# A change to a kernel

A Trainium2 kernel in Tile for eight cores. Each change is traced through the code before it is run; then its result is given, and at the end why.

## The inputs

From the reference program:

~~~python
kernel_name = 'mk_recurrent_d1_jaxref_r8_bebc3c'
~~~

The reference program's inputs, by name, type and shape, before any split over the cores:

~~~text
L0_attn_x: bfloat16 [16, 512, 128]
L0_attn_norm_gamma: bfloat16 [128]
L0_attn_norm_beta: bfloat16 [128]
L0_attn_in_w: bfloat16 [128, 512]
L0_attn_in_b: bfloat16 [512]
L0_attn_dw_w: bfloat16 [256, 7]
L0_attn_dw_b: bfloat16 [256]
L0_attn_log_decay: bfloat16 [256]
L0_attn_mix_w: bfloat16 [256, 256]
L0_attn_mix_b: bfloat16 [256]
L0_attn_out_w: bfloat16 [256, 128]
L0_attn_out_b: bfloat16 [128]
L0_ffn_Wr: bfloat16 [128, 8]
L0_ffn_Wg: bfloat16 [8, 128, 512]
L0_ffn_Wu: bfloat16 [8, 128, 512]
L0_ffn_Wd: bfloat16 [8, 512, 128]
~~~

## The kernel

This version passes the check below.

~~~python
import concourse.bass as bass
import concourse.tile as tile
from concourse import mybir
from concourse.libnrt import get_dma_mask_from_physical, logical_to_physical_core_id, PhysicalAddress
from concourse.masks import make_identity, make_upper_triangular
F32 = mybir.dt.float32
BF = mybir.dt.bfloat16
I32 = mybir.dt.int32
ACT = mybir.ActivationFunctionType
OP = mybir.AluOpType
AX = mybir.AxisListType
ET = mybir.EngineType
NE, HID, T, KC = 8, 512, 512, 7
CAP = 104
EPS = 1e-5
DSCALE = float(1.0 / (12.0 ** 0.5))
LAT = {"PE": 197, "ACT": 170, "DVE": 180, "POOL": 170}
SELF = {"PE": 0, "ACT": 120, "DVE": 127, "POOL": 105}
AHEAD = 120
LAG0 = 6
OVD = 5
class Task:
    def __init__(self, name, eng, dur, deps, fn, due, acq, rel):
        self.name, self.eng, self.dur, self.deps, self.fn = name, eng, dur, deps, fn
        self.due, self.acq, self.rel = due, acq, rel
        self.start = self.end = None
class Plan:
    def __init__(self, clocks, banks):
        self.clk, self.tasks, self.B = dict(clocks), {}, {}
        self.free = {b: 0 for b in banks}
        self.own, self.held = {}, {}
    def add(self, name, eng, dur, deps, fn, due, acq=None, rel=()):
        self.tasks[name] = Task(name, eng, dur, [d for d in deps if d], fn, due, acq, rel)
    def ready(self, x):
        r = 0
        for d in x.deps:
            y = self.tasks[d]
            if y.end is None:
                return None
            r = max(r, y.end + (SELF[y.eng] if y.eng == x.eng else LAT.get(y.eng, 0)))
        if x.acq:
            key, n, cls, cap = x.acq
            if self.held.get(cls, 0) + n > cap or len(self.free) < n:
                return None
            r = max(r, sorted(self.free.values())[n - 1])
        return r
    def solve(self):
        left = list(self.tasks.values())
        order = []
        while left:
            best = None
            cand = {}
            for x in left:
                r = self.ready(x)
                if r is None:
                    continue
                e = max(self.clk.values()) if x.eng == "ALL" else self.clk[x.eng]
                cand.setdefault(x.eng, []).append((max(r, e), x))
            for eng, c in cand.items():
                s0 = min(s for s, _ in c)
                s, x = min(((s, x) for s, x in c if s <= s0 + AHEAD), key=lambda v: (v[1].due, v[0]))
                if best is None or s < best[0]:
                    best = (s, x)
            s, x = best
            x.start, x.end = s, s + x.dur
            if x.eng == "ALL":
                for k in self.clk:
                    self.clk[k] = x.end
            else:
                self.clk[x.eng] = x.end
            if x.acq:
                key, n, cls, _ = x.acq
                bs = sorted(self.free, key=lambda b: (self.free[b], b))[:n]
                for b in bs:
                    del self.free[b]
                self.own[key] = (bs, cls)
                self.B[key] = bs
                self.held[cls] = self.held.get(cls, 0) + n
            for key in x.rel:
                bs, cls = self.own.pop(key)
                self.held[cls] -= len(bs)
                for b in bs:
                    self.free[b] = x.end + LAT.get(x.eng, 0)
            left.remove(x)
            order.append(x)
        order.sort(key=lambda x: x.start)
        return order
def input_shard_spec():
    return {"L0_attn_x": (("core_a", "core_b", "hbm"), None, None)}
def kernel(tc, ins, outs):
    groups = [list(range(8))]
    with (
        tc.sbuf_pool(name="const", bufs=1) as cp,
        tc.sbuf_pool(name="work", bufs=3) as kp,
        tc.psum_pool(name="ps", bufs=1) as pp,
    ):
        recv = cp.tile([128, 16, 512], BF, name="recv")
        with tc.collective(replica_groups=groups, sems=4, shared_outs=[recv[:]]) as cc:
            Kern(tc, ins, outs[0], cc, recv, cp, kp, pp).run()
class Kern:
    def __init__(self, tc, ins, out, cc, recv, cp, kp, pp):
        self.tc, self.nc, self.ins, self.out = tc, tc.nc, ins, out
        self.cc, self.recv, self.cp, self.kp, self.pp = cc, recv, cp, kp, pp
    def t(self, shape, dt, name):
        return self.cp.tile(shape, dt, name=name)
    def bank(self, i):
        return self.PS[:, i, :]
    def bankb(self, i):
        return self.PS[:, i, :].bitcast(BF)[:, 0:512].rearrange("p (n c) -> p n c", n=4)
    def load(self):
        nc, ins, t = self.nc, self.ins, self.t
        S, D = nc.scalar, nc.sync
        self.X = t([128, 8, 128], BF, "X")
        for s in range(2):
            (D if s == 0 else S).dma_start(out=self.X[:, 4 * s : 4 * s + 4, :], in_=ins["L0_attn_x"][s].rearrange("(p n) c -> p n c", n=4))
        def vec(nm, k, eng):
            v = t([128, k], BF, "v_" + nm)
            eng.dma_start(out=v[:], in_=ins["L0_attn_" + nm][:].rearrange("(k p) -> p k", p=128))
            return v
        self.inw = t([128, 512], BF, "inw")
        D.dma_start(out=self.inw[:], in_=ins["L0_attn_in_w"][:, :])
        self.dww = t([128, 2, KC], BF, "dww")
        S.dma_start(out=self.dww[:], in_=ins["L0_attn_dw_w"][:, :].rearrange("(m p) k -> p m k", p=128))
        self.wr = t([128, NE], BF, "wr")
        S.dma_start(out=self.wr[:], in_=ins["L0_ffn_Wr"][:, :])
        self.gam = vec("norm_gamma", 1, D)
        self.bet = vec("norm_beta", 1, D)
        self.inb = vec("in_b", 4, D)
        self.ldc = vec("log_decay", 2, D)
        self.mxw = t([128, 2, 256], BF, "mxw")
        D.dma_start(out=self.mxw[:], in_=ins["L0_attn_mix_w"][:, :].rearrange("(m p) k -> p m k", p=128))
        self.dwb = vec("dw_b", 2, D)
        self.mxb = vec("mix_b", 2, D)
        self.ouw = t([128, 2, 128], BF, "ouw")
        D.dma_start(out=self.ouw[:], in_=ins["L0_attn_out_w"][:, :].rearrange("(m p) k -> p m k", p=128))
        self.oub = t([128, 128], BF, "oub")
        D.dma_start(out=self.oub[:], in_=ins["L0_attn_out_b"][:].partition_broadcast(128))
        self.wg, self.wu, self.wd = [], [], []
        for e in range(NE):
            a, b, d = t([128, HID], BF, f"wg{e}"), t([128, HID], BF, f"wu{e}"), t([128, 4, 128], BF, f"wd{e}")
            D.dma_start(out=a[:], in_=ins["L0_ffn_Wg"][e])
            D.dma_start(out=b[:], in_=ins["L0_ffn_Wu"][e])
            D.dma_start(out=d[:], in_=ins["L0_ffn_Wd"][e].rearrange("(p k) c -> p k c", k=4))
            self.wg.append(a)
            self.wu.append(b)
            self.wd.append(d)
    def consts(self):
        nc, t = self.nc, self.t
        G, V, S = nc.gpsimd, nc.vector, nc.scalar
        self.PS = self.pp.tile([128, 8, 512], F32, name="PS")
        self.zer = t([128, 512], BF, "zer")
        V.memset(self.zer[:], 0.0)
        wm = t([128, 1], F32, "wm")
        V.memset(wm[:], 0.0)
        S.activation(wm[:], wm[:], ACT.Silu)
        self.ones = t([128, 128], BF, "ones")
        V.memset(self.ones[:], 1.0)
        self.ident = t([128, 128], BF, "ident")
        make_identity(nc, self.ident[:])
        self.tie = t([128, NE], F32, "tie")
        G.iota(self.tie[:], [[-1, NE]], base=NE, channel_multiplier=0, allow_small_or_imprecise_dtypes=True)
        self.ltri = t([128, 128], BF, "ltri")
        make_upper_triangular(nc, self.ltri[:], 1.0, diag=False)
        self.iota = t([128, CAP, NE], BF, "iota")
        G.iota(self.iota[:], [[1, CAP], [0, NE]], base=1, channel_multiplier=0, allow_small_or_imprecise_dtypes=True)
        self.accD = t([128, 8, 128], BF, "accD")
        self.st = t([128, 8, 6], F32, "st")
        self.mv = t([128, 8, 2], F32, "mv")
        self.rr = t([128, 2, 8], F32, "rr")
        self.nmr = t([128, 8], F32, "nmr")
        self.xn1 = t([128, 8, 128], BF, "xn1")
        self.xn2 = t([128, 8, 128], BF, "xn2")
        self.xT = t([128, 8, 128], BF, "xT")
        self.sr = t([128, 8, 128], BF, "sr")
        self.xo = t([128, 8, 128], BF, "xo")
        self.G = t([128, 8, CAP, NE], BF, "G")
        self.Gw = t([128, 8, NE, CAP], BF, "Gw")
        self.GT = t([CAP, NE, 8, 128], BF, "GT")
        self.vb = [t([128, 2, T + 8], BF, f"vb{s}") for s in range(2)]
        for s in range(2):
            V.memset(self.vb[s][:, :, 0:8], 0.0)
        self.diag = t([128, 2, KC, 128], BF, "diag")
        self.dwf = t([128, 2, KC], F32, "dwf")
        self.dec = t([128, 2], F32, "dec")
        self.thd = t([128, 2], F32, "thd")
        self.cbias = t([128, 2], F32, "cbias")
        self.inws = t([128, 512], BF, "inws")
        self.ub = t([128, 4], F32, "ub")
        self.ubh = t([128, 2], F32, "ubh")
        self.cs = t([128, NE], F32, "cs")
        self.ouwh = t([128, 2, 128], BF, "ouwh")
    def stats(self, s):
        V = self.nc.vector
        r = range(4 * s, 4 * s + 4)
        return [lambda n=n: V.bn_stats(self.st[:, n, :], self.X[:, n, :]) for n in r] + [
            lambda n=n: V.bn_aggr(self.mv[:, n, :], self.st[:, n, :]) for n in r]
    def rstd(self, s):
        V, t = self.nc.vector, self.t
        a = slice(4 * s, 4 * s + 4)
        var = self.mv[:, a, 1]
        ve, y, w = (t([128, 2, 4], F32, f"{k}{s}") for k in ("ve", "ynr", "wnr"))
        L = [
            lambda: V.tensor_scalar(ve[:, 0, :], var, EPS, None, OP.add),
            lambda: V.tensor_scalar(ve[:, 1, :], var, 1.0 + EPS, EPS * EPS, OP.mult, OP.add),
            lambda: V.tensor_scalar(y[:].bitcast(I32), ve[:].bitcast(I32), -0.5, 1596981241.0, OP.mult, OP.add),
        ]
        for it, (ca, cb) in enumerate(((-0.703952253, 1.681914091), (-0.5, 1.5))):
            o = self.rr[:, :, a] if it == 1 else y[:]
            L += [
                lambda ca=ca: V.scalar_tensor_tensor(w[:], y[:], ca, y[:], OP.mult, OP.mult),
                lambda: V.tensor_tensor(w[:], w[:], ve[:], OP.mult),
                lambda cb=cb, o=o: V.scalar_tensor_tensor(o, w[:], cb, y[:], OP.add, OP.mult),
            ]
        return L
    def norm2(self, s):
        V = self.nc.vector
        return [lambda n=n: V.tensor_scalar(self.xn2[:, n, :], self.X[:, n, :], self.mv[:, n, 0:1], self.rr[:, 1, n : n + 1], OP.subtract, OP.mult)
                for n in range(4 * s, 4 * s + 4)]
    def nmr_(self, s):
        a = slice(4 * s, 4 * s + 4)
        self.nc.vector.scalar_tensor_tensor(self.nmr[:, a], self.mv[:, a, 0], -1.0, self.rr[:, 0, a], OP.mult, OP.mult)
    def norm1(self, n):
        self.nc.scalar.activation(self.xn1[:, n, :], self.X[:, n, :], ACT.Identity, bias=self.nmr[:, n : n + 1], scale=self.rr[:, 0, n : n + 1])
    def resid(self, s):
        a = slice(4 * s, 4 * s + 4)
        self.nc.gpsimd.tensor_tensor(self.xo[:, a, :], self.xn1[:, a, :], self.oub[:].unsqueeze(1).to_broadcast([128, 4, 128]), OP.add)
    def raw_t(self, s):
        S, P = self.nc.scalar, self.nc.tensor
        px = self.bankb(s)
        for n in range(4):
            P.transpose(px[:, n, :], self.X[:, 4 * s + n, :], self.ident[:])
        S.copy(self.xT[:, 4 * s : 4 * s + 4, :], px)
    def prep(self):
        V, S, P = self.nc.vector, self.nc.scalar, self.nc.tensor
        ps = self.bank(7)
        for j in range(4):
            P.matmul(ps[:, j : j + 1], self.inw[:, j * 128 : (j + 1) * 128], self.bet[:, 0:1], start=True, stop=True)
        P.matmul(ps[:, 8 : 8 + NE], self.ones[:], self.wr[:], start=True, stop=True)
        S.activation(self.thd[:], self.ldc[:], ACT.Tanh, scale=0.5)
        L = [
            lambda: V.tensor_tensor(self.ub[:], ps[:, 0:4], self.inb[:], OP.add),
            lambda: V.tensor_copy(self.cs[:], ps[:, 8 : 8 + NE]),
            lambda: V.tensor_scalar(self.ubh[:], self.ub[:, 0:2], 0.5, None, OP.mult),
            lambda: V.tensor_scalar(self.dec[:], self.thd[:], 0.5, 0.5, OP.mult, OP.add),
        ]
        return L
    def diags(self, m, eng):
        if eng is self.nc.scalar:
            return [lambda k=k: eng.activation(self.diag[:, m, k, :], self.ident[:], ACT.Identity, scale=self.dwf[:, m, k : k + 1]) for k in range(KC)]
        return [lambda k=k: eng.tensor_scalar(self.diag[:, m, k, :], self.ident[:], self.dwf[:, m, k : k + 1], None, OP.mult) for k in range(KC)]
    def logits(self, s):
        P = self.nc.tensor
        self.plg = self.bank(7)[:, 64:128]
        for n in range(4 * s, 4 * s + 4):
            P.matmul(self.plg[:, n * NE : n * NE + NE], self.xT[:, n, :], self.wr[:], start=True, stop=True)
    def route_tiles(self):
        t = self.t
        sh = self.sh = [128, 8, NE]
        for k in ("lg", "lg2", "eq", "o1", "o2"):
            setattr(self, k, t(sh, F32, k))
        self.A = t(sh, BF, "A")
        self.m1, self.m2, self.q = t([128, 8], F32, "m1"), t([128, 8], F32, "m2"), t([128, 8], F32, "q")
    def route(self, s):
        V = self.nc.vector
        a = slice(4 * s, 4 * s + 4)
        sh = [128, 4, NE]
        tb = self.tie[:].unsqueeze(1).to_broadcast(sh)
        lg, lg2, eq, q = self.lg[:, a, :], self.lg2[:, a, :], self.eq[:, a, :], self.q[:, a]
        def first_max(src, m, oh):
            return [
                lambda: V.tensor_reduce(m, src, AX.X, OP.max),
                lambda: V.tensor_tensor(eq, src, m.unsqueeze(2).to_broadcast(sh), OP.is_equal),
                lambda: V.tensor_tensor(eq, eq, tb, OP.mult),
                lambda: V.tensor_reduce(q, eq, AX.X, OP.max),
                lambda: V.tensor_tensor(oh, tb, q.unsqueeze(2).to_broadcast(sh), OP.is_equal),
            ]
        o1, o2 = self.o1[:, a, :], self.o2[:, a, :]
        return ([
            lambda: V.tensor_tensor(lg, self.mv[:, a, 0].unsqueeze(2).to_broadcast(sh), self.cs[:].unsqueeze(1).to_broadcast(sh), OP.mult),
            lambda: V.tensor_tensor(lg, self.b(f"lg{s}")[:, 0:32].rearrange("p (n e) -> p n e", e=NE), lg, OP.subtract),
        ] + first_max(lg, self.m1[:, a], o1)
            + [lambda: V.scalar_tensor_tensor(lg2, o1, -3.0e38, lg, OP.mult, OP.add)]
            + first_max(lg2, self.m2[:, a], o2)
            + [lambda: V.tensor_tensor(self.A[:, a, :], o1, o2, OP.add)])
    def place_tiles(self):
        self.pm = self.t(self.sh, BF, "pm")
        self.cw = self.t(self.sh, BF, "cw")
        self.cmx = self.t([128, 2], F32, "cmx")
        self.flag = self.t([1, 1], I32, "flag")
    def onehot(self, n):
        V = self.nc.vector
        V.tensor_tensor(self.G[:, n], self.iota[:], self.pm[:, n, :].unsqueeze(1).to_broadcast([128, CAP, NE]), OP.is_equal)
    def wonehot(self, n):
        self.nc.gpsimd.tensor_tensor(self.Gw[:, n], self.G[:, n].rearrange("p j e -> p e j"), self.cw[:, n, :].unsqueeze(2).to_broadcast([128, NE, CAP]), OP.mult)
    def overflow(self, bk):
        tc, nc, t, ins = self.tc, self.nc, self.t, self.ins
        V, S, P, D, G = nc.vector, nc.scalar, nc.tensor, nc.sync, nc.gpsimd
        fv = nc.values_load(self.flag[0:1, 0:1], min_val=0, max_val=1,
                            skip_runtime_bounds_check_because="a comparison writes 0 or 1")
        cwo = t([128, 8, NE], F32, "cwo")
        cwe = t([128, 8], F32, "cwe")
        x1T = t([128, 2, 4, 128], BF, "x1T")
        acc = t([128, 8, 128], F32, "accf")
        hh = t([128, 4, T], BF, "hh")
        sl = t([128, T], BF, "slo")
        a, b, d = t([128, HID], BF, "wgo"), t([128, HID], BF, "wuo"), t([128, 4, 128], BF, "wdo")
        with tc.If(fv > 0, preferred_fallthrough_block=False):
            V.scalar_tensor_tensor(cwo[:], self.pm[:], float(CAP), self.cw[:], OP.is_gt, OP.mult)
            V.memset(acc[:], 0.0)
            for s in range(2):
                p1 = self.bankb(bk[2])
                for n in range(4):
                    P.transpose(p1[:, n, :], self.xn1[:, 4 * s + n, :], self.ident[:])
                V.tensor_copy(x1T[:, s], p1)
            with tc.For_i(0, NE) as e:
                D.dma_start(out=a[:], in_=ins["L0_ffn_Wg"][bass.ds(e, 1)].rearrange("o c h -> c (o h)"))
                D.dma_start(out=b[:], in_=ins["L0_ffn_Wu"][bass.ds(e, 1)].rearrange("o c h -> c (o h)"))
                D.dma_start(out=d[:], in_=ins["L0_ffn_Wd"][bass.ds(e, 1)].rearrange("o (p k) c -> p (o k) c", k=4))
                V.tensor_copy(cwe[:], cwo[:, :, bass.ds(e, 1)].rearrange("p n o -> p (n o)"))
                for s in range(2):
                    xr = x1T[:, s].rearrange("c n p -> c (n p)")
                    for k in range(4):
                        pg, pu = self.bank(bk[0]), self.bank(bk[1])
                        P.matmul(pg[:], a[:, k:HID:4], xr, start=True, stop=True)
                        P.matmul(pu[:], b[:, k:HID:4], xr, start=True, stop=True)
                        S.activation(sl[:], pg[:], ACT.Silu)
                        V.tensor_tensor(hh[:, k, :], pu[:], sl[:], OP.mult)
                    pe = self.bank(bk[2])
                    for n in range(4):
                        for k in range(4):
                            P.matmul(pe[:, n * 128 : n * 128 + 128], hh[:, k, n * 128 : n * 128 + 128], d[:, k, :], start=(k == 0), stop=(k == 3))
                    for n in range(4):
                        q = 4 * s + n
                        V.scalar_tensor_tensor(acc[:, q, :], pe[:, n * 128 : n * 128 + 128], cwe[:, q : q + 1], acc[:, q, :], OP.mult, OP.add)
            V.tensor_copy(self.accD[:], acc[:])
    def send(self, o, n0, n1, idx, last):
        tc, nc, cc, recv, out = self.tc, self.nc, self.cc, self.recv, self.out
        s, a, b = n0 // 4, n0 % 4, (n1 - 1) % 4 + 1
        eng = [ET.Pool, ET.SP] + ([ET.Activation] if last else [])
        for arm in tc.SwitchCoreId(eng):
            me = arm.logical % 8
            base = arm.logical - me
            phys0 = logical_to_physical_core_id(base, arm.node_id_4)
            if me:
                p0 = PhysicalAddress.from_phys(phys0 % 128, node_id=arm.node_id_4)
                cc.remote_dma(
                    recv[:, 2 * me + s, a * 128 : b * 128],
                    o[:].rearrange("p n c -> p (n c)"),
                    remote_sem=cc.sems[idx],
                    pid=p0.pnc,
                    routing_id=p0.rid,
                    dma_engine_mask=get_dma_mask_from_physical(int(arm) % 128, phys0 % 128),
                )
            else:
                ov = out[:, :, :].rearrange("q (p n) c -> p q n c", n=4)
                nc.sync.dma_start(out=ov[:, s, a:b, :], in_=o[:])
                if idx == 0:
                    cc.wait_entry_barrier(synchronizes=[recv[:]])
                inc = 0
                for r in range(1, 8):
                    pr = logical_to_physical_core_id(base + r, arm.node_id_4) % 128
                    inc += bin(get_dma_mask_from_physical(pr, phys0 % 128)).count("1")
                cc.wait_inc(cc.sems[idx], inc, acquire=[recv[:]])
                for eng, r0, r1 in ((nc.sync, 1, 5), (nc.scalar if last else nc.sync, 5, 8)):
                    eng.dma_start(
                        out=ov[:, 2 * r0 + s : 2 * r1 + s - 1 : 2, a:b, :],
                        in_=recv[:, 2 * r0 + s : 2 * r1 + s - 1 : 2, a * 128 : b * 128].rearrange("p q (n c) -> p q n c", c=128))
    def run(self):
        with self.tc.manual_schedule(engines={ET.PE, ET.Activation, ET.DVE, ET.Pool}):
            self.go()
    def warm(self, n):
        for _ in range(n):
            self.nc.tensor.matmul(self.bank(3), self.zer[:, 0:128], self.zer[:], start=True, stop=True)
    def go(self):
        V, G, S, P = self.nc.vector, self.nc.gpsimd, self.nc.scalar, self.nc.tensor
        def each(L):
            for f in L:
                f()
        self.load()
        self.consts()
        self.route_tiles()
        self.place_tiles()
        self.plg = {}
        self.warm(8)
        G.tensor_copy(self.dwf[:], self.dww[:])
        G.memset(self.accD[:], 0.0)
        gamf = self.t([128, 1], F32, "gamf")
        S.copy(gamf[:], self.gam[:])
        S.activation(self.inws[:], self.inw[:], ACT.Identity, scale=gamf[:, 0:1])
        each(self.stats(0))
        self.raw_t(0)
        self.raw_t(1)
        pre = self.prep()
        each(self.rstd(0))
        each(self.norm2(0))
        each(pre)
        self.nmr_(0)
        self.warm(2)
        self.p = Plan({"PE": 14490, "ACT": 14320, "DVE": 15250, "POOL": 12900},
                      {0: 14400, 1: 14400, 2: 0, 3: 14490, 4: 0, 5: 0, 6: 0, 7: 15250})
        self.front()
        self.experts()
        for x in self.p.solve():
            x.fn()
        self.send(self.o[3], 6, 8, 3, True)
    def b(self, key, i=0):
        return self.bank(self.p.B[key][i])
    def bb(self, key):
        return self.bankb(self.p.B[key][0])
    def front(self):
        V, G, S, P = self.nc.vector, self.nc.gpsimd, self.nc.scalar, self.nc.tensor
        t, add = self.t, self.p.add
        def one(key):
            return (key, 1, "T", 8 if key[:2] in self.early else 2)
        self.early = {"t0", "v0", "g0", "c0", "lg", "po", "t1", "v1", "g1"}
        def chain(pre, eng, durs, fns, deps, due):
            prev = deps
            for k, (d, f) in enumerate(zip(durs, fns)):
                add(f"{pre}.{k}", eng, d, prev, f, due + 0.001 * k)
                prev = [f"{pre}.{k}"]
            return prev[0]
        xnT = [t([128, T], BF, f"xnT{s}") for s in range(2)]
        tg = [t([128, 2, T], BF, f"tg{s}") for s in range(2)]
        gv = [t([128, 2, T], BF, f"gv{s}") for s in range(2)]
        sc = [t([128, 2, T], BF, f"sc{s}") for s in range(2)]
        def tr(s):
            for n in range(4):
                P.transpose(self.bb(f"t{s}")[:, n, :], self.xn2[:, 4 * s + n, :], self.ident[:])
        def trc(s):
            S.copy(xnT[s][:].rearrange("c (p n) -> c p n", n=4), self.bb(f"t{s}").rearrange("c n p -> c p n"))
        def proj(key, col, s):
            P.matmul(self.b(key), self.inws[:, col : col + 128], xnT[s][:], start=True, stop=True)
        def lgt(s):
            self.plg[s] = self.b(f"lg{s}")
            for j in range(4):
                P.matmul(self.plg[s][:, j * NE : j * NE + NE], self.xT[:, 4 * s + j, :], self.wr[:], start=True, stop=True)
        def conv(s, m, k0, k1):
            for k in range(k0, k1):
                P.matmul(self.b(f"c{s}{m}"), self.diag[:, m, k, :], self.vb[s][:, m, 2 + k : 2 + k + T], start=(k == 0), stop=False)
        def mixin(s, m):
            for q in range(2):
                P.matmul(self.b(f"c{s}{m}"), self.mxw[:, q, m * 128 : m * 128 + 128], sc[s][:, q, :], start=False, stop=(q == 1))
        def scan(s, m, h):
            w = T // 2
            c = slice(h * w, h * w + w)
            init = sc[s][:, m, w - 1 : w] if h else 0.0
            V.tensor_tensor_scan(sc[s][:, m, c], self.dec[:, m : m + 1].to_broadcast([128, w]), self.vb[s][:, m, 8 + h * w : 8 + h * w + w], init, OP.mult, OP.add)
        def gate(s, m):
            V.scalar_tensor_tensor(gv[s][:, m, :], self.b(f"c{s}{m}"), self.cbias[:, m : m + 1], tg[s][:, m, :], OP.add, OP.mult)
        def yres(s):
            P.matmul(self.b(f"y{s}"), self.ident[:], self.xo[:, 4 * s : 4 * s + 4, :].rearrange("p n c -> p (n c)"), start=True, stop=False)
        def ymm(s):
            for n in range(4):
                for m in range(2):
                    P.matmul(self.b(f"y{s}")[:, n * 128 : n * 128 + 128], gv[s][:, m, n:T:4], self.ouwh[:, m, :], start=False, stop=(n == 3 and m == 1))
        def yev(s):
            S.copy(self.sr[:, 4 * s : 4 * s + 4, :], self.b(f"y{s}").rearrange("p (n c) -> p n c", n=4))
        def pos(s):
            A = self.A[:, 4 * s : 4 * s + 4, :]
            bk = self.b(f"po{s}")
            posv = bk[:, 0:32].rearrange("p (n e) -> p n e", e=NE)
            cntv = bk[:, 32:48].rearrange("p (n e) -> p n e", e=NE)
            P.matmul(bk[:, 0:32], self.ltri[:], A.rearrange("p n e -> p (n e)"), start=True, stop=False)
            P.matmul(posv[:, 1::2, :], self.ones[:], A[:, 0::2, :], start=False, stop=True)
            P.matmul(cntv, self.ones[:], A[:, 0::2, :], start=True, stop=False)
            P.matmul(cntv, self.ones[:], A[:, 1::2, :], start=False, stop=True)
        def pmf(s):
            a = slice(4 * s, 4 * s + 4)
            V.scalar_tensor_tensor(self.pm[:, a, :], self.b(f"po{s}")[:, 0:32].rearrange("p (n e) -> p n e", e=NE), 1.0, self.A[:, a, :], OP.add, OP.mult)
        def cmx(s):
            V.tensor_reduce(self.cmx[:, s : s + 1], self.b(f"po{s}")[:, 32:48], AX.X, OP.max)
        def flag():
            V.tensor_scalar(self.flag[:], self.cmx[0:1, 0:1], self.cmx[0:1, 1:2], float(CAP), OP.max, OP.is_gt)
        w = {}
        for s in range(2):
            for k in ("df", "th", "w1", "w2"):
                w[k, s] = t([128, 4], F32, f"{k}_{s}")
        def wa(s):
            a = slice(4 * s, 4 * s + 4)
            G.tensor_tensor(w["df", s][:], self.m1[:, a], self.m2[:, a], OP.subtract)
            G.tensor_tensor(w["df", s][:], w["df", s][:], self.rr[:, 0, a], OP.mult)
        def wb(s):
            S.activation(w["th", s][:], w["df", s][:], ACT.Tanh, scale=0.5)
        def wc(s):
            a, sh = slice(4 * s, 4 * s + 4), [128, 4, NE]
            o1, o2 = self.o1[:, a, :], self.o2[:, a, :]
            G.tensor_scalar(w["w1", s][:], w["th", s][:], 0.5, 0.5, OP.mult, OP.add)
            G.tensor_scalar(w["w2", s][:], w["th", s][:], -0.5, 0.5, OP.mult, OP.add)
            G.tensor_tensor(o1, o1, w["w1", s][:].unsqueeze(2).to_broadcast(sh), OP.mult)
            G.tensor_tensor(o2, o2, w["w2", s][:].unsqueeze(2).to_broadcast(sh), OP.mult)
            G.tensor_tensor(self.cw[:, a, :], o1, o2, OP.add)
        dg0 = self.diags(0, G)
        dg1 = self.diags(1, V)
        for k in range(KC):
            add(f"dg0.{k}", "POOL", 574, [], dg0[k], -9 + 0.1 * k)
            add(f"dg1.{k}", "DVE", 163, [], dg1[k], -4 + 0.1 * k)
        add("cb", "POOL", 144, [], lambda: G.tensor_tensor(self.cbias[:], self.dwb[:], self.mxb[:], OP.add), -1)
        add("ouwh", "POOL", 812, [], lambda: G.tensor_scalar(self.ouwh[:], self.ouw[:], 0.5, None, OP.mult), 4)
        st1 = self.stats(1)
        for n in range(4):
            add(f"bs.{n}", "DVE", 202, [], st1[n], -6 + 0.1 * n)
            add(f"ba.{n}", "DVE", 75, [f"bs.{n}"], st1[4 + n], -5.5 + 0.1 * n)
        rs1 = self.rstd(1)
        r1 = chain("rstd", "DVE", [71, 71, 73] + [77] * 6, rs1, [f"ba.{n}" for n in range(4)], -5)
        n21 = self.norm2(1)
        for n in range(4):
            add(f"n2.{n}", "DVE", 223, [r1], n21[n], -4.9 + 0.1 * n)
        add("nmr1", "DVE", 73, [r1], lambda: self.nmr_(1), -2)
        for n in range(8):
            add(f"n1.{n}", "ACT", 387, ["nmr1"] if n > 3 else [], lambda n=n: self.norm1(n), (-6, -5.9, 3, 3.1, 9, 9.5, 10, 10.5)[n])
        for s in range(2):
            add(f"xo{s}", "POOL", 1105, [f"n1.{n}" for n in range(4 * s, 4 * s + 4)], lambda s=s: self.resid(s), (4.5, 14)[s])
        D = {"t": (-20, -3), "v": (-19, -2.5), "g": (-18, -2.2), "lg": (-20, -19.5), "c": (-8, 8), "sc": (-1, 6), "gt": (2, 12), "y": (4, 14)}
        for s in range(2):
            add(f"t{s}", "PE", 264, [f"n2.{n}" for n in range(4)] if s else [], lambda s=s: tr(s), D["t"][s], acq=one(f"t{s}"))
            add(f"tc{s}", "ACT", 478, [f"t{s}"], lambda s=s: trc(s), D["t"][s], rel=[f"t{s}"])
            add(f"lg{s}", "PE", 104, [], lambda s=s: lgt(s), D["lg"][s], acq=one(f"lg{s}"))
            for m in range(2):
                add(f"v{s}{m}", "PE", 263, [f"tc{s}"], lambda s=s, m=m: proj(f"v{s}{m}", 256 + 128 * m, s), D["v"][s] + .1 * m, acq=one(f"v{s}{m}"))
                add(f"vc{s}{m}", "ACT", 571, [f"v{s}{m}"], lambda s=s, m=m: S.activation(self.vb[s][:, m, 8:], self.b(f"v{s}{m}"), ACT.Identity, bias=self.ub[:, 2 + m : 3 + m]), D["v"][s] + .1 * m, rel=[f"v{s}{m}"])
                add(f"g{s}{m}", "PE", 263, [f"tc{s}"], lambda s=s, m=m: proj(f"g{s}{m}", 128 * m, s), D["g"][s] + .1 * m, acq=one(f"g{s}{m}"))
                add(f"gc{s}{m}", "ACT", 571, [f"g{s}{m}"], lambda s=s, m=m: S.activation(tg[s][:, m, :], self.b(f"g{s}{m}"), ACT.Tanh, bias=self.ubh[:, m : m + 1], scale=0.5), D["g"][s] + .1 * m, rel=[f"g{s}{m}"])
                add(f"ca{s}{m}", "PE", 4 * 263, [f"vc{s}{m}"] + [f"dg{m}.{k}" for k in range(4)], lambda s=s, m=m: conv(s, m, 0, 4), D["c"][s] + 2.5 * m, acq=one(f"c{s}{m}"))
                add(f"cb{s}{m}", "PE", 3 * 263, [f"ca{s}{m}"] + [f"dg{m}.{k}" for k in range(4, 7)], lambda s=s, m=m: conv(s, m, 4, 7), D["c"][s] + 2.5 * m)
                for h in range(2):
                    add(f"sc{s}{m}{h}", "DVE", 580, [f"vc{s}{m}", f"sc{s}{m}0" if h else None], lambda s=s, m=m, h=h: scan(s, m, h), D["sc"][s] + m + .4 * h)
                add(f"mx{s}{m}", "PE", 526, [f"cb{s}{m}", f"sc{s}01", f"sc{s}11"], lambda s=s, m=m: mixin(s, m), D["gt"][s] + 2 * m)
                add(f"gt{s}{m}", "DVE", 663, [f"mx{s}{m}", f"p1{s}", "cb"], lambda s=s, m=m: gate(s, m), D["gt"][s] + 2 * m, rel=[f"c{s}{m}"])
            add(f"p1{s}", "DVE", 335, [f"gc{s}0", f"gc{s}1"], lambda s=s: V.tensor_scalar(tg[s][:], tg[s][:], 1.0, None, OP.add), D["gt"][s] - 1)
            add(f"ya{s}", "PE", 263, [f"xo{s}", f"gt{s}1"], lambda s=s: yres(s), D["y"][s] + 2, acq=one(f"y{s}"))
            add(f"yb{s}", "PE", 528, [f"ya{s}", f"gt{s}0", f"gt{s}1", "ouwh"], lambda s=s: ymm(s), D["y"][s] + 2)
            add(f"yc{s}", "ACT", 478, [f"yb{s}"], lambda s=s: yev(s), D["y"][s] + 2, rel=[f"y{s}"])
            rt = self.route(s)
            base = (-10, 3)[s]
            lasts = [f"lg{s}"] + (["ba.3"] if s else [])
            add(f"r{s}.0", "DVE", 102, lasts[1:], rt[0], base)
            add(f"r{s}.1", "DVE", 102, [f"r{s}.0", f"lg{s}"], rt[1], base if s == 0 else -8, rel=[f"lg{s}"])
            last = f"r{s}.1"
            for k in range(2, len(rt)):
                add(f"r{s}.{k}", "DVE", 102, [last], rt[k], base + .01 * k)
                last = f"r{s}.{k}"
            add(f"po{s}", "PE", 60, [last], lambda s=s: pos(s), base, acq=one(f"po{s}"))
            add(f"pm{s}", "DVE", 102, [f"po{s}"], lambda s=s: pmf(s), base + .5)
            add(f"cx{s}", "DVE", 81, [f"po{s}", f"pm{s}"], lambda s=s: cmx(s), base + .6, rel=[f"po{s}"])
            add(f"wa{s}", "POOL", 420, [last, "nmr1" if s else None], lambda s=s: wa(s), base + .5)
            add(f"wb{s}", "ACT", 97, [f"wa{s}"], lambda s=s: wb(s), base + .5)
            add(f"wc{s}", "POOL", 1200, [f"wb{s}"], lambda s=s: wc(s), base + .5)
        add("flag", "DVE", 130, ["cx0", "cx1"], flag, 4)
        add("OV", "ALL", 700, ["flag", "wc1"] + [f"n1.{n}" for n in range(8)], lambda: self.overflow(self.p.B["ov"]), OVD, acq=("ov", 3, "T", 8), rel=["ov"])
    def experts(self):
        V, G, S, P, kp = self.nc.vector, self.nc.gpsimd, self.nc.scalar, self.nc.tensor, self.kp
        add = self.p.add
        xg, h, eo, sl = {}, {}, {}, {}
        self.sg, self.o = {}, {}
        C4 = 4 * CAP
        def gather(i):
            p, e = divmod(i, NE)
            for j in range(2):
                n = 2 * p + j
                P.matmul(self.b(f"x{i}")[:, 0:CAP], self.xn1[:, n, :], self.G[:, n, :, e], start=(j == 0), stop=(j == 1))
        def xev(i):
            xg[i] = kp.tile([128, CAP], BF, name="xg")
            S.copy(xg[i][:], self.b(f"x{i}")[:, 0:CAP])
        def up(i, j):
            w = (self.wg, self.wu)[j][i % NE]
            for k in range(4):
                P.matmul(self.b(f"u{i}", j)[:, k * CAP : k * CAP + CAP], w[:, k:HID:4], xg[i][:], start=True, stop=True)
        def silu(i):
            sl[i] = kp.tile([128, C4], BF, name="sl")
            S.activation(sl[i][:], self.b(f"u{i}", 0)[:, 0:C4], ACT.Silu)
        def mul(i):
            h[i] = kp.tile([128, C4], BF, name="h")
            V.tensor_tensor(h[i][:], self.b(f"u{i}", 1)[:, 0:C4], sl.pop(i)[:], OP.mult)
        def down(i):
            for k in range(4):
                P.matmul(self.b(f"d{i}")[0:CAP, 0:128], h[i][:, k * CAP : k * CAP + CAP], self.wd[i % NE][:, k, :], start=(k == 0), stop=(k == 3))
        def eev(i):
            eo[i] = kp.tile([CAP, 128], BF, name="eo", bufs=10)
            S.copy(eo[i][:], self.b(f"d{i}")[0:CAP, 0:128])
        def gt(i):
            p, e = divmod(i, NE)
            for j in range(2):
                for r in range(2):
                    P.transpose(self.bb(f"k{i}")[0:CAP, 2 * j + r, :], self.Gw[:, 2 * p + r, e + j, :], self.ident[:])
        def gtc(i):
            p, e = divmod(i, NE)
            V.tensor_copy(self.GT[:, e : e + 2, 2 * p : 2 * p + 2, :], self.bb(f"k{i}")[0:CAP].rearrange("p (j i) c -> p j i c", j=2))
        def scat(i):
            p, e = divmod(i, NE)
            n0 = 2 * p
            acc = self.b(f"A{p}")[:, 0:256]
            if e == 0:
                P.matmul(acc, self.ident[:], self.accD[:, n0 : n0 + 2, :].rearrange("p n c -> p (n c)"), start=True, stop=False)
            for r in range(2):
                P.matmul(acc[:, r * 128 : r * 128 + 128], self.GT[:, e, n0 + r, :], eo[i][:], start=False, stop=(e == NE - 1 and r == 1))
        def fa(p):
            self.sg[p] = self.t([128, 2, 128], BF, f"sg{p}")
            S.activation(self.sg[p][:], self.b(f"A{p}")[:, 0:256].rearrange("p (n c) -> p n c", n=2), ACT.Silu, scale=DSCALE)
        def fb(p):
            a = slice(2 * p, 2 * p + 2)
            self.o[p] = self.t([128, 2, 128], BF, f"o{p}")
            V.tensor_tensor(self.o[p][:], self.sr[:, a, :], self.sg[p][:], OP.mult)
            V.tensor_tensor(self.o[p][:], self.o[p][:], self.X[:, a, :], OP.add)
        for n in range(8):
            p = n // 2
            add(f"G{n}", "DVE", 502, [f"pm{n // 4}"], lambda n=n: self.onehot(n), (-7, 5, 13, 21)[p] + .3 * (n % 2))
            add(f"W{n}", "POOL", 1910, [f"G{n}", f"wc{n // 4}"], lambda n=n: self.wonehot(n), (0, 6, 13, 21)[p] + .3 * (n % 2))
        for i in range(4 * NE):
            p, e = divmod(i, NE)
            add(f"x{i}", "PE", 106, [f"G{2 * p}", f"G{2 * p + 1}", f"n1.{2 * p}", f"n1.{2 * p + 1}"], lambda i=i: gather(i), i - 1.3, acq=(f"x{i}", 1, "G", 1))
            add(f"xc{i}", "ACT", 138, [f"x{i}"], lambda i=i: xev(i), i - .8, rel=[f"x{i}"])
            add(f"u{i}", "PE", 212, [f"xc{i}"], lambda i=i: up(i, 0), i, acq=(f"u{i}", 2, "U", 4))
            add(f"w{i}", "PE", 212, [f"u{i}"], lambda i=i: up(i, 1), i)
            add(f"s{i}", "ACT", 398, [f"u{i}"], lambda i=i: silu(i), i)
            add(f"m{i}", "DVE", 502, [f"s{i}", f"w{i}"], lambda i=i: mul(i), i, rel=[f"u{i}"])
            add(f"d{i}", "PE", 264, [f"m{i}"], lambda i=i: down(i), i + 1.5, acq=(f"d{i}", 1, "D", 1))
            add(f"dc{i}", "ACT", 158, [f"d{i}"], lambda i=i: eev(i), i + 1.6, rel=[f"d{i}"])
            lag = LAG0 if p == 0 else 3
            if i % 2 == 0:
                add(f"k{i}", "PE", 264, [f"W{2 * p}", f"W{2 * p + 1}"], lambda i=i: gt(i), i + lag - 1.5, acq=(f"k{i}", 1, "K", 1))
                add(f"kc{i}", "DVE", 331, [f"k{i}"], lambda i=i: gtc(i), i + lag - .8, rel=[f"k{i}"])
            add(f"a{i}", "PE", 132 + (131 if e == 0 else 0), [f"dc{i}", f"kc{i - i % 2}", f"a{i - 1}" if e else ("OV" if p == 0 else None)], lambda i=i: scat(i), i + lag,
                acq=(f"A{p}", 1, "A", 1) if e == 0 else None)
            if e == NE - 1:
                add(f"fa{p}", "ACT", 264, [f"a{i}"], lambda p=p: fa(p), i + lag + .1, rel=[f"A{p}"])
                add(f"fb{p}", "DVE", 530, [f"fa{p}", f"yc{p // 2}"], lambda p=p: fb(p), i + lag + 1)
                if p < 3:
                    add(f"se{p}", "POOL", 900, [f"fb{p}"], lambda p=p: self.send(self.o[p], 2 * p, 2 * p + 2, p, False), i + lag + 2)
~~~

## The check

Each version is built for the chip and then run in the instruction-level simulator with its race detector on. The run must end, and the outputs must be finite and agree with the reference within bounds. A version can fail by a data race, a semaphore race, a deadlock, NaN or inf, wrong values, a read of memory that it has not written, or a refusal by the build. The simulator fills memory that was never written with NaN and refuses most reads of bytes that still belong to an earlier tile. Tile gives a tile its slot at its first write; tiles of one tag take their slots in the order in which the code first writes them, while other ready work may be reordered; a deadlock over slots is found when the kernel is built. The race detector takes semaphore waits and drains, with what follows from them, as order. Queue order serves between TensorE's matmuls and transposes, except in the row-tile case below; on another engine it does not order a compute instruction's write after an earlier compute instruction's read, whatever the distance. It also counts as data races, when nothing orders them, two engines on one PSUM bank and 32-partition quadrant, reads included; two matmuls from different row tiles of one tiling mode into one bank and quadrant; and two Pool instructions in which different Q7 cores both read or both write the same 16 partitions, the cores being counted from each operand's start partition. A wait on an engine's compute instruction covers its earlier compute instructions. Most reads of SBUF or PSUM bytes last written under another tensor's name are refused, padding included.

## Change 1, to the kernel above

~~~diff
--- before.py
+++ after.py
@@ -392,12 +392,14 @@
         self.raw_t(1)
         pre = self.prep()
         each(self.rstd(0))
-        each(self.norm2(0))
-        each(pre)
-        self.nmr_(0)
         self.warm(2)
-        self.p = Plan({"PE": 14490, "ACT": 14320, "DVE": 15250, "POOL": 12900},
-                      {0: 14400, 1: 14400, 2: 0, 3: 14490, 4: 0, 5: 0, 6: 0, 7: 15250})
+        self.p = Plan({"PE": 14490, "ACT": 14320, "DVE": 13950, "POOL": 13000},
+                      {0: 14400, 1: 14400, 2: 0, 3: 14490, 4: 0, 5: 0, 6: 0, 7: 15400})
+        for n, f in enumerate(self.norm2(0)):
+            self.p.add(f"m2.{n}", "DVE", 223, [], f, -30 + n)
+        self.p.add("nmr0", "DVE", 73, [], lambda: self.nmr_(0), -12)
+        for n, f in enumerate(pre):
+            self.p.add(f"pre.{n}", "DVE", 73, [] if n < 2 else ["pre.0"], f, -26 + n)
         self.front()
         self.experts()
         for x in self.p.solve():
@@ -507,23 +509,23 @@
             add(f"n2.{n}", "DVE", 223, [r1], n21[n], -4.9 + 0.1 * n)
         add("nmr1", "DVE", 73, [r1], lambda: self.nmr_(1), -2)
         for n in range(8):
-            add(f"n1.{n}", "ACT", 387, ["nmr1"] if n > 3 else [], lambda n=n: self.norm1(n), (-6, -5.9, 3, 3.1, 9, 9.5, 10, 10.5)[n])
+            add(f"n1.{n}", "ACT", 387, [f"nmr{n // 4}"], lambda n=n: self.norm1(n), (-6, -5.9, 3, 3.1, 9, 9.5, 10, 10.5)[n])
         for s in range(2):
             add(f"xo{s}", "POOL", 1105, [f"n1.{n}" for n in range(4 * s, 4 * s + 4)], lambda s=s: self.resid(s), (4.5, 14)[s])
         D = {"t": (-20, -3), "v": (-19, -2.5), "g": (-18, -2.2), "lg": (-20, -19.5), "c": (-8, 8), "sc": (-1, 6), "gt": (2, 12), "y": (4, 14)}
         for s in range(2):
-            add(f"t{s}", "PE", 264, [f"n2.{n}" for n in range(4)] if s else [], lambda s=s: tr(s), D["t"][s], acq=one(f"t{s}"))
+            add(f"t{s}", "PE", 264, [f"{('m2', 'n2')[s]}.{n}" for n in range(4)], lambda s=s: tr(s), D["t"][s], acq=one(f"t{s}"))
             add(f"tc{s}", "ACT", 478, [f"t{s}"], lambda s=s: trc(s), D["t"][s], rel=[f"t{s}"])
             add(f"lg{s}", "PE", 104, [], lambda s=s: lgt(s), D["lg"][s], acq=one(f"lg{s}"))
             for m in range(2):
                 add(f"v{s}{m}", "PE", 263, [f"tc{s}"], lambda s=s, m=m: proj(f"v{s}{m}", 256 + 128 * m, s), D["v"][s] + .1 * m, acq=one(f"v{s}{m}"))
-                add(f"vc{s}{m}", "ACT", 571, [f"v{s}{m}"], lambda s=s, m=m: S.activation(self.vb[s][:, m, 8:], self.b(f"v{s}{m}"), ACT.Identity, bias=self.ub[:, 2 + m : 3 + m]), D["v"][s] + .1 * m, rel=[f"v{s}{m}"])
+                add(f"vc{s}{m}", "ACT", 571, [f"v{s}{m}", "pre.0"], lambda s=s, m=m: S.activation(self.vb[s][:, m, 8:], self.b(f"v{s}{m}"), ACT.Identity, bias=self.ub[:, 2 + m : 3 + m]), D["v"][s] + .1 * m, rel=[f"v{s}{m}"])
                 add(f"g{s}{m}", "PE", 263, [f"tc{s}"], lambda s=s, m=m: proj(f"g{s}{m}", 128 * m, s), D["g"][s] + .1 * m, acq=one(f"g{s}{m}"))
-                add(f"gc{s}{m}", "ACT", 571, [f"g{s}{m}"], lambda s=s, m=m: S.activation(tg[s][:, m, :], self.b(f"g{s}{m}"), ACT.Tanh, bias=self.ubh[:, m : m + 1], scale=0.5), D["g"][s] + .1 * m, rel=[f"g{s}{m}"])
+                add(f"gc{s}{m}", "ACT", 571, [f"g{s}{m}", "pre.2"], lambda s=s, m=m: S.activation(tg[s][:, m, :], self.b(f"g{s}{m}"), ACT.Tanh, bias=self.ubh[:, m : m + 1], scale=0.5), D["g"][s] + .1 * m, rel=[f"g{s}{m}"])
                 add(f"ca{s}{m}", "PE", 4 * 263, [f"vc{s}{m}"] + [f"dg{m}.{k}" for k in range(4)], lambda s=s, m=m: conv(s, m, 0, 4), D["c"][s] + 2.5 * m, acq=one(f"c{s}{m}"))
                 add(f"cb{s}{m}", "PE", 3 * 263, [f"ca{s}{m}"] + [f"dg{m}.{k}" for k in range(4, 7)], lambda s=s, m=m: conv(s, m, 4, 7), D["c"][s] + 2.5 * m)
                 for h in range(2):
-                    add(f"sc{s}{m}{h}", "DVE", 580, [f"vc{s}{m}", f"sc{s}{m}0" if h else None], lambda s=s, m=m, h=h: scan(s, m, h), D["sc"][s] + m + .4 * h)
+                    add(f"sc{s}{m}{h}", "DVE", 580, [f"vc{s}{m}", f"sc{s}{m}0" if h else None, "pre.3"], lambda s=s, m=m, h=h: scan(s, m, h), D["sc"][s] + m + .4 * h)
                 add(f"mx{s}{m}", "PE", 526, [f"cb{s}{m}", f"sc{s}01", f"sc{s}11"], lambda s=s, m=m: mixin(s, m), D["gt"][s] + 2 * m)
                 add(f"gt{s}{m}", "DVE", 663, [f"mx{s}{m}", f"p1{s}", "cb"], lambda s=s, m=m: gate(s, m), D["gt"][s] + 2 * m, rel=[f"c{s}{m}"])
             add(f"p1{s}", "DVE", 335, [f"gc{s}0", f"gc{s}1"], lambda s=s: V.tensor_scalar(tg[s][:], tg[s][:], 1.0, None, OP.add), D["gt"][s] - 1)
@@ -532,7 +534,7 @@
             add(f"yc{s}", "ACT", 478, [f"yb{s}"], lambda s=s: yev(s), D["y"][s] + 2, rel=[f"y{s}"])
             rt = self.route(s)
             base = (-10, 3)[s]
-            lasts = [f"lg{s}"] + (["ba.3"] if s else [])
+            lasts = [f"lg{s}", "ba.3" if s else "pre.1"]
             add(f"r{s}.0", "DVE", 102, lasts[1:], rt[0], base)
             add(f"r{s}.1", "DVE", 102, [f"r{s}.0", f"lg{s}"], rt[1], base if s == 0 else -8, rel=[f"lg{s}"])
             last = f"r{s}.1"
~~~

### Trace

1. The diff in order.
 - `go`: `each(self.norm2(0))`, `each(pre)` and `self.nmr_(0)` leave straight-line code. They touch `xn2`, `ub`, `cs`, `ubh`, `dec`, `nmr` and PSUM bank 7.
 - `Plan`: the DVE clock goes 15250 to 13950, POOL 12900 to 13000, bank 7 from 15250 to 15400.
 - New DVE tasks `m2.0`-`m2.3`, `nmr0`, `pre.0`-`pre.3`.
 - `n1.{n}` depends on `nmr{n // 4}`; `t0` depends on `m2.*`.
 - `vc` gains `pre.0`, `gc` gains `pre.2`, `sc` gains `pre.3`.
 - `r0.0` gains `pre.1`; `r1.0` keeps only `ba.3`.

2. How order arises. `solve` returns tasks sorted by `start`, and `for x in self.p.solve(): x.fn()` emits them in that order. Tile derives waits from accesses as emitted, so a reader emitted before its writer would get no wait on it and would find unwritten or old bytes. Every moved write must therefore start before each of its readers. A dependent starts at or after `y.end` plus a non-negative latency and every duration is positive, so a listed dependency, direct or through a chain, gives strictly later emission.

3. Are the new names distinct in `self.tasks`, a dict that silently overwrites? Expert tasks are `m0`..`m31`; the new ones are `m2.0`..`m2.3`, with a dot. `pre.*` and `nmr0` are unused elsewhere, and `nmr1` stays its own task. No entry is lost.

4. Do the closures bind correctly? `norm2` uses `lambda n=n`, and `f` is passed to `add` as an object at each trip. The `pre` list order is `ub`, `cs`, `ubh`, `dec`, giving `pre.0` = ub, `pre.1` = cs, `pre.2` = ubh, `pre.3` = dec. `ubh` reads `ub`, and `pre.2` depends on `pre.0`. `dec` reads `thd`, which `self.prep()` has emitted through `S.activation` before the plan. `m2` and `nmr0` read `mv` and `rr[..., 0:4]`, both emitted by `each(self.stats(0))` and `each(self.rstd(0))`, which remain in place.

5. Readers, one buffer at a time.
 - `xn2[:, 0:4]`: only `tr(0)`, task `t0`, with all four `m2.n` listed. For s=1 the expression `('m2', 'n2')[s]` gives `n2`, as before.
 - `nmr[:, 0:4]`: `norm1(0..3)`, with `nmr0` for n//4 = 0; n=4..7 get `nmr1`.
 - `ub[:, 2:4]`: `vc` for both s and m, with `pre.0`.
 - `ubh`: `gc`, with `pre.2`.
 - `dec`: `scan`, with `pre.3` on both halves.
 - `cs`: the first function of `route(s)`. `r0.0` has `lasts[1:]` = `["pre.1"]`. `r1.0` has only `["ba.3"]`.

6. Can `r1.0` be emitted before `pre.1`? The DVE clock is 13950. `m2.0`-`m2.3`, `nmr0`, `pre.0`, `pre.1`, `bs.*` and `dg1.*` need no prior task and are ready at that clock. Selection is the lowest `due` within 120 of the earliest: -30, -29, -28, -27, then `pre.0` at -26 and `pre.1` at -25. With durations of 223 the starts are 13950, 14173, 14396, 14619, then 14842 and 14915. `bs.*` has due near -6 and cannot be chosen first, so `ba.3` and `r1.0` follow much later. The missing edge is harmless in this schedule.

7. The rest of that run: `pre.2` is ready at 14915 + 127 = 15042. The DVE clock is 14988, so 15042 is inside the 120 window and its due of -24 wins. `pre.3` then starts at 15115 and ends at 15188. `pre.2` precedes the first `gc` and `pre.3` the first scan anyway, by dependency.

8. Does any task take bank 7 before `pre.0` and `pre.1` read it? `Plan.free[7]` is 15400, and `ready` takes the free time of the nth bank, so no acquisition of bank 7 starts below 15400. The reads start at 14842 and 14915, so they are emitted first, and Tile then orders a later matmul into that bank behind them. On silicon an unordered TensorE write against a VectorE read of one bank and quadrant is a collision, the Trainium skill's PSUM page says; here the dependency is recorded. Banks 0, 1 and 3 carry accesses emitted before the plan, so Tile orders those too.

9. `warm(2)` moved relative to DVE work only. It writes bank 3 with `zer`; no moved instruction touches either. The matmuls stay on PE in order.

10. Could the solver run out of candidates? That would leave `best` as None and break at `s, x = best`. At PE clock 14490 `t0` is now ready only at 14842 + 180 = 15022, so `lg0` and `lg1` take banks first. `lg0` is released by `r0.1`, which needs `pre.1` and `lg0`; `lg1` by `r1.1`, which needs `ba.3`. Neither needs another bank. `t0`, `v0`, `g0`, `c0` are in `early` with cap 8, and eight banks exist. The new dependencies all end at tasks with no acquisition, so they add no cycle.

11. Pool slots under a shifted order: `xg`, `sl` and `h` have three slots, `eo` has ten. `sl` and `h` stay bounded by the U cap of 4 banks, two experts in flight. With u0 and u1 holding U, `xg` for experts 2, 3 and 4 can fill the three slots; an `xc5` ahead of `u2` would wait on a PE reader, and an `x6` ahead of `u2` could then close a cycle. `eo` similarly needs `a0` before `dc10`, and `a0` waits on `OV`. Does the change move these? The old DVE clock of 15250 followed the work that now occupies 13950 to about 15261, including `nmr0`'s 73. `nmr0`, due -12, is placed near 15188, ahead of `r0` tasks. DVE thus resumes within some tens of nanoseconds of the old point. `n1.0` now starts after `nmr0` plus latency, about 15440, instead of filling ACT from 14320, but `G0` follows the whole `r0` chain of 13 serial steps and remains the later input to `x0`. The full solve cannot be done by hand; nothing shows the slots overtaken.

12. Operands are unchanged instructions on the same engine and memory. VectorE reading bank 7 takes a single PSUM tensor in each of `pre.0` and `pre.1`, within the PSUM page's limit of one. No space is added.

13. Weighing: no unwritten read remains. The riskiest new access is `r1.0` reading `cs` without its own edge, closed by `pre.1` at due -25 starting at 14915, before any `ba`. The residual risk is a slot cycle from a reordered expert stage, which no printed line establishes. A pass is forecast.

Verdict before the run: it passes the check (chance of passing: 82 in 100).

### Result

The version deadlocked.

~~~text
concourse.bass_interp.DeadlockException: Deadlock detected!
Tile xg_446 (needed by I-447, InstTensorCopy from kernel.py::565) is waiting for a slot of tag 'xg' (without tag= or offset=, a tile's tag is its name) of pool 'work' (bufs=3); all of that tag's slots are held by xg_432, xg_436, xg_439.
If the tiles on a line above must be live at the same time, raise bufs= for their tag or give some of them another tag.
Core 0, ins I-455, InstTensorCopy from kernel.py::432 deadlocked waiting for instruction I-447, InstTensorCopy from kernel.py::565 to start in instruction I-455
Core 0, ins I-460, InstActivation from kernel.py::572 deadlocked waiting for instruction I-455, InstTensorCopy from kernel.py::432 to start in instruction I-460
Core 0, ins I-463, InstMatmult from kernel.py::434 deadlocked waiting for instruction I-455, InstTensorCopy from kernel.py::432 to complete in instruction I-463
Core 0, ins I-464, InstActivation from kernel.py::223 deadlocked waiting for instruction I-460, InstActivation from kernel.py::572 to start in instruction I-464
Core 0, ins I-465, InstMatmult from kernel.py::434 deadlocked waiting for instruction I-447, InstTensorCopy from kernel.py::565 to complete in instruction I-465
Core 0, ins I-465, InstMatmult from kernel.py::434 deadlocked waiting for instruction I-455, InstTensorCopy from kernel.py::432 to complete in instruction I-465
Core 0, ins I-465, InstMatmult from kernel.py::434 deadlocked waiting for instruction I-463, InstMatmult from kernel.py::434 to start in instruction I-465
Core 0, ins I-467, InstActivation from kernel.py::522 deadlocked waiting for instruction I-463, InstMatmult from kernel.py::434 to complete in instruction I-467
Core 0, ins I-467, InstActivation from kernel.py::522 deadlocked waiting for instruction I-464, InstActivation from kernel.py::223 to start in instruction I-467
Core 0, ins I-468, InstMatmult from kernel.py::434 deadlocked waiting for instruction I-455, InstTensorCopy
~~~

## Trying a fix

Step 11 names this slot cycle: `xg_446` for I-447, a copy in `xev`, finds all three slots held by `xg_432`, `xg_436`, `xg_439`, and I-455 and I-460 queue behind it. `Plan` models no slots, so `xg` needs room for every expert; `eo` and `h` share the slip.

~~~diff
--- before.py
+++ after.py
@@ -562,5 +562,5 @@
                 P.matmul(self.b(f"x{i}")[:, 0:CAP], self.xn1[:, n, :], self.G[:, n, :, e], start=(j == 0), stop=(j == 1))
         def xev(i):
-            xg[i] = kp.tile([128, CAP], BF, name="xg")
+            xg[i] = kp.tile([128, CAP], BF, name="xg", bufs=4 * NE)
             S.copy(xg[i][:], self.b(f"x{i}")[:, 0:CAP])
         def up(i, j):
@@ -572,5 +572,5 @@
             S.activation(sl[i][:], self.b(f"u{i}", 0)[:, 0:C4], ACT.Silu)
         def mul(i):
-            h[i] = kp.tile([128, C4], BF, name="h")
+            h[i] = kp.tile([128, C4], BF, name="h", bufs=NE)
             V.tensor_tensor(h[i][:], self.b(f"u{i}", 1)[:, 0:C4], sl.pop(i)[:], OP.mult)
         def down(i):
@@ -578,5 +578,5 @@
                 P.matmul(self.b(f"d{i}")[0:CAP, 0:128], h[i][:, k * CAP : k * CAP + CAP], self.wd[i % NE][:, k, :], start=(k == 0), stop=(k == 3))
         def eev(i):
-            eo[i] = kp.tile([CAP, 128], BF, name="eo", bufs=10)
+            eo[i] = kp.tile([CAP, 128], BF, name="eo", bufs=4 * NE)
             S.copy(eo[i][:], self.b(f"d{i}")[0:CAP, 0:128])
         def gt(i):
~~~

There are 32 experts and now 32 slots each for `xg` and `eo`, so no copy in `xev` or `eev` can wait for a slot. `sl` stays bounded by the two experts that the U banks admit, and `h` gets eight slots. The added space is about 16 KiB per partition on roughly 145 KiB, under the 208 KiB usable. The remaining risk is a fault that the deadlock hid, such as an emission before its writer, which the trace's dependencies argue against. Chance of passing: 88 in 100.

The patched version passed the check.

The pass confirms that with 32 `xg` slots no copy in `xev` waits for one. It cures the fault for the check and gives up SBUF, not order; it was not run on a chip. "There are 32 experts" is false: `NE` is 8, with 32 passes. "needs room for every expert" overstates: an edge from `w{i - 3}` to `x{i}` is another place to mend. The `h` and `eo` hunks are not proven: no run tested them alone. "roughly 145 KiB" is low: the printed tiles sum to about 155 KiB per partition, which with the added space is still under 208 KiB.

## Why change 1 failed

The rule comes from the check's text: a tag's tiles get slots in the order of their first writes, so with `bufs=3` a tile's first write needs a slot whose tile's readers have finished, which is the tile three earlier when the tiles are read in order. `Plan` counts PSUM banks in `held` but no SBUF slots, and `x{i}` has no edge from `w{i - 3}`. Before the change only the computed order protected these lines.

On a chip. The build stops while the instructions are being ordered, so no program exists and nothing reaches a chip.

The trace in hindsight. Step 11 went wrong. It raised the right kind of cycle (the printed part of the message has a `trc` copy and `proj` matmuls waiting behind the stuck `xev` copy, and nothing in it shows `x6`), then closed it with "nothing shows the slots overtaken", although nothing printed prevented it: no edge from `w{i}` to a later `x` or `xc`.

It argued from DVE resuming near its old point. Yet step 10 had `t0` ready at 14842 + 180 = 15022 against a PE clock of 14490, 532 later, which delays `tc0` and the projections behind it. Step 11 had `n1.0` start at about 15440 on ScalarE instead of 14320, but 15440 is only when it is ready: `tc0`, ready at 15022 + 264 + 197 = 15483 with a due of -20, lies inside the 120 window and goes first, so `n1.0` starts at 15483 + 478 = 15961. Before the change `n1.0` preceded `tc0` and `t0` preceded `lg0`; both orders are now reversed, so the order of ScalarE and TensorE tasks was not preserved.

"`sl` and `h` stay bounded by the U cap" is false for `h`: `m{i}` releases U, while `h` lives until `d{i}`. The patched version gives `h` eight slots; whether three would also have jammed was not run. The "13 serial steps" of the `r0` chain are a miscount: `route` returns 14 functions, `r0.0` to `r0.13`, though the argument does not turn on it.

Step 2's emission argument is sound for data order but says nothing of slots. The order could have been computed from the printed planner.

To carry over. When a change alters clocks or dependencies in a planner that fixes engine order but does not model tile slots, check for every rotating tag that an explicit edge, or a cap that the planner counts, places the readers of tile i before the first write of tile i + bufs, or that the tag has a slot for every tile. Without either, recompute the order instead of assuming it survived.
